# A change to a kernel

A Trainium2 kernel in raw Bass. Each change is traced through the code before it is run; then its result is given, and at the end why.

## The kernel

This version passes the check below. Parts that the changes do not touch are left out, as marked.

~~~python
from contextlib import ExitStack, nullcontext
from itertools import chain
import concourse.bass as bass
from concourse import mybir
ALU = mybir.AluOpType
ACT = mybir.ActivationFunctionType
F32 = mybir.dt.float32
F32R = mybir.dt.float32r
BF16 = mybir.dt.bfloat16
U32 = mybir.dt.uint32
AX = mybir.AxisListType.X
STAGES = ["moe0", "ret", "moe0", "bin", "attn", "bin", "moe2", "ssd2", "moe2", "moe3", "ssd3", "moe3"]
EPS = 1e-5
NT = 8
WP, GU = 1248, 736
CAP = 384
HALF = 4
MAIN = 256
# ... lines 19 to 33 left out
class Engine:
    def __init__(self, done, sure=False, e=None):
        self.e, self.done, self.last, self.seen, self.sure = e or Dry(), done, None, {}, sure
    def wait_ge(self, signal, *label):
        value = signal.at[label] if label and self.sure else signal.at.get(label, 0) if label else signal.n
        if value > self.seen.get(signal, 0):
            self.seen[signal] = value
            self.e.wait_ge(signal.sem, value)
    def then_inc(self, signal, *label, by=1):
        signal.n += by
        if label:
            signal.at[label] = signal.n
        if self.last is not None:
            self.last.then_inc(signal.sem, by)
        return self
    def frees(self, bank):
        bank.readers.append((self.done, self.done.n))
        return self
    def mark(self, *label):
        self.done.at[label] = self.done.n
    def mm(self, o, l, r, start, stop):
        self.last = self.e.matmul(o, l, r, start=start, stop=stop, skip_group_check=True)
        return self
# ... lines 57 to 59 left out
    def act(self, o, a, f, **kw):
        self.last = self.e.activation(o, a, f, **kw)
        return self
    def tt(self, o, a, b, op):
        self.last = self.e.tensor_tensor(o, a, b, op)
        return self
    def ts(self, o, a, s1, op0, s2=None, op1=None, **kw):
        self.last = self.e.tensor_scalar(o, a, s1, s2, op0, **(dict(kw, op1=op1) if op1 is not None else kw))
        return self
    def stt(self, o, a, s, b, op0, op1, **kw):
        self.last = self.e.scalar_tensor_tensor(out=o, in0=a, scalar=s, in1=b, op0=op0, op1=op1, **kw)
        return self
# ... lines 72 to 77 left out
    def copy(self, o, a):
        self.last = self.e.tensor_copy(o, a)
        return self
# ... lines 81 to 95 left out
    def memset(self, o, x):
        self.last = self.e.memset(o, x)
        return self
# ... lines 99 to 111 left out
        self.aps, self.uses, self.order, self.old = aps, {}, [], []
    def restart(self):
        self.old, self.order = self.order, []
    def take(self, pe, *key):
        k = len(self.order)
        b = Bank(k, self.aps[k % 8])
        self.order.append(b)
        self.uses[key] = b
        if k >= 8 and len(self.old) > k:
            assert self.old[k - 8].readers
            for signal, value in self.old[k - 8].readers:
                if value > pe.seen.get(signal, 0):
                    pe.seen[signal] = value
                    pe.e.wait_ge(signal.sem, value)
        return b.ap
    def of(self, *key):
        return self.uses[key]
# ... lines 129 to 140 left out
def build(nc, D, out):
    ctx = ExitStack()
    with ctx:
# ... lines 144 to 149 left out
        PE, V, A, G = (sig(n) for n in ("pe_done", "dve_done", "act_done", "pool_done"))
        banks = [ctx.enter_context(nc.psum_tensor(f"ps{i}", [128, 512], F32)) for i in range(8)]
        ps = Psum([b[:, :] for b in banks])
        X = sb("X", [128, NT, 256])
        cst = sb("cst", [128, 5, 128])
        ident, tri, stri, iota, stl = (cst[:, i, :] for i in range(5))
# ... lines 156 to 191 left out
        def W(*shape):
            return carve("work", shape)
        def rnd(a):
            for lo, hi, t in views[a.tensor.name]:
                if lo <= a.offset < hi:
                    ap = [list(x) for x in a.ap]
                    assert a.offset + sum((n - 1) * abs(st) for st, n in ap[1:]) < hi
                    ap[0][0] = hi - lo
                    return bass.AP(tensor=t, offset=a.offset - lo, ap=ap)
        def f32(a):
            return rnd(a).bitcast(F32)
# ... lines 203 to 211 left out
        def bc(ap, shape):
            return ap.to_broadcast(shape)
        wts, wdma = {}, {}
        def weights(key, names):
            wdma[key] = sig("w_" + key)
            todo = []
            for n, shape, bcast in names:
                wts[n] = carve("wt", shape)
                todo.append((wts[n], D[n].partition_broadcast(128) if bcast else D[n]))
            return todo
        def ssd_weights(key, di, nh, wg):
            return weights(key, [(key + "_wdt", (2, nh), 0), (key + "_wbc", (2, 256), 0), (key + "_cw", (di // 128 + 2, 4), 0),
                                 (key + "_cb", (di // 128 + 2,), 0), (key + "_nw", (di // 128,), 0),
                                 (key + "_dtb", (nh,), 1), (key + "_Al", (nh,), 1), (key + "_D", (nh,), 1)] + wg)
# ... lines 226 to 232 stand in the diff
                                       ("ret_Gx", (4, 68), 0), ("ret_nw", (2,), 0), ("ret_fw", (2,), 0),
                                       ("ret_fc1b", (8,), 0), ("ret_fc2b", (256,), 1)])
        wload["bin"] = weights("bin", [("bin_w", (2, 256), 0), ("bin_b", (256,), 1)])
        wload["attn"] = weights("attn", [("attn_wq", (2, 512), 0), ("attn_wk", (2, 512), 0), ("attn_wv", (2, 256), 0),
# ... lines 237 to 241 left out
        wload["moe2"] = weights("moe2", [("moe2_wr", (2, 8), 0), ("moe2_w", (8, 2, 256), 0), ("moe2_b", (256,), 0)])
        wload["ssd2"] = ssd_weights("ssd2", 512, 8, [("ssd2_wg", (3072,), 0)])
        def load_weights(sp, key):
            for a, src in wload[key]:
                sp.dma(a, src).then_inc(wdma[key], "all", by=16)
# ... lines 247 to 249 left out
        xe = nc.dram_tensor("xe", (ROWS, 256), F32).ap()
        ye = nc.dram_tensor("ye", (SLOTS, 256), F32).ap()
        ecap, zero = sb("ecap", [128, 288]), sb("zero", [128, 256])
        zeros = bc(zero[:, :].unsqueeze(1), [128, 32, 256])
# ... lines 254 to 280 left out
        def a_norm(a, step, si, t):
            if step == "na":
                a.wait_ge(V, "mv", si, t)
                a.act(lrs[:, 0, t:t + 1], lmv[:, t, 1:2], ACT.Sqrt, bias=epsc[:, 0:1]).then_inc(A, "sd", si, t)
# ... lines 285 to 481 left out
        def pe_half(pe, si, h, seg):
            n = HALF
            if seg == 0:
                wr = wts["moe0_wr"]
                b = ps.take(pe, "logit", si, h)
                pe.wait_ge(wdma["moe0"], "all")
# ... lines 488 to 506 left out
        def v_places(v, pos, sel, drop, limit):
            v.ts(R0.keep, pos, float(limit), ALU.is_lt).then_inc(V)
# ... lines 509 to 514 left out
        def v_rows(v, o):
# ... lines 516 to 519 left out
            v.ts(R0.pf, R0.topc[:, :, 0:6], -1.0, ALU.add).then_inc(V)
            v.wait_ge(V)
            v.copy(o, R0.pf)
        def v_half(v, si, h, seg):
# ... lines 524 to 542 left out
            elif seg == 3:
                v.wait_ge(V)
                v.tt(r.s, r.s2, bc(sm[:, 2, :].unsqueeze(2), [128, n, 32]), ALU.mult).then_inc(V)
# ... lines 546 to 548 left out
            elif seg == 4:
# ... lines 550 to 552 left out
                v.ts(sm[:, 1, :], sm[:, 1, :], 1e-20, ALU.add).then_inc(V)
# ... lines 554 to 559 left out
            elif seg == 5:
                v.wait_ge(V)
                v.ts(r.sel, r.s2, 0.0, ALU.is_lt).then_inc(V)
# ... lines 563 to 565 left out
                v.tt(r.cw, r.cw, bc(sm[:, 2, :].unsqueeze(2), [128, n, 32]), ALU.mult).then_inc(V)
            elif seg == 6:
                v.wait_ge(V)
                v.copy(r.selB, r.sel).then_inc(V)
                v.copy(r.preB[:, 0, :], r.base).then_inc(V)
# ... lines 571 to 574 left out
            elif seg == 8:
# ... lines 576 to 578 left out
                if h:
# ... lines 580 to 583 left out
                    v.ts(most, most, float(MAIN), ALU.is_gt).then_inc(V)
                    v.wait_ge(V)
                    v.copy(over, most).then_inc(V, "over", si)
                else:
                    v.tt(r.base, r.preB[:, n - 1, :], r.selB[:, n - 1, :], ALU.add).then_inc(V)
                v.wait_ge(s_ecap, "all")
                v.tt(r.code, pos, bc(ecap[:, 0:32].unsqueeze(1), [128, n, 32]), ALU.add).then_inc(V)
                v.wait_ge(V)
                v.tt(r.code, r.code, drop, ALU.subtract).then_inc(V)
# ... lines 593 to 607 left out
            elif seg == 17:
                v.ts(r.pf, r.pf, float(SLOTS - 1), ALU.min).then_inc(V)
# ... lines 610 to 612 left out
                v.copy(get[:, cs, :], r.pf).then_inc(V, "get", si, h)
# ... lines 614 to 617 left out
            if 17 <= seg < 23:
                v.wait_ge(V)
                v.tt(r.code, r.codes, bc(r.topc[:, :, seg - 17:seg - 16], [128, n, 32]), ALU.is_equal).then_inc(V)
# ... lines 621 to 625 left out
        def g_half(g, si, h, seg):
            if seg == 9 and h:
                g_overflow(g, si)
            if 9 <= seg < 17:
                t, rows = (seg - 9) // 2, R0.puts[:, half_tiles(1), :] if h else R0.putM
# ... lines 631 to 684 left out
        for si in (0, 2):
# ... lines 686 to 704 left out
        def pe_overflow(pe, si):
            o, m = OV[si], M0
            wgu, wd = parts(m.ow)
# ... lines 708 to 808 left out
        def pe_moe0(pe, si):
            for s in order[si]:
# ... lines 811 to 840 left out
                elif s[0] == "mid":
                    e = s[1]
                    hi, lo = M0.xT[e % 2]
# ... lines 844 to 859 left out
        def a_moe0(a, si):
            for s in order[si]:
# ... lines 862 to 886 left out
                elif s[0] == "mid":
                    e = s[1]
                    hi, lo = M0.aT[e % 2]
# ... lines 890 to 913 left out
        def v_moe0(v, si):
            for s in order[si]:
# ... lines 916 to 943 left out
                elif s[0] == "in":
                    e = s[1]
                    hi, lo = M0.xT[e % 2]
# ... lines 947 to 954 left out
                elif s[0] == "mid":
                    e = s[1]
                    hi, lo = M0.aT[e % 2]
# ... lines 958 to 981 left out
        def sp_rows(sp, si, e):
            rows = xe[e * CAP:e * CAP + MAIN, :].rearrange("(j p) d -> p j d", p=128)
            sp.dma(M0.xs[e % 4], rows).then_inc(s_xs[e % 4], si, e, by=16)
        def sp_moe0(sp, si):
# ... lines 986 to 995 left out
            for s in order[si]:
# ... lines 997 to 1011 left out
                elif s[0] == "out":
# ... lines 1013 to 1016 left out
                    rows = ye[e * CAP:e * CAP + MAIN, :].rearrange("(j p) d -> p j d", p=128)
# ... lines 1018 to 1037 left out
        M1.R, M1.t1 = W(4, 4, 17), W(4, 4, 17)
# ... lines 1039 to 1143 left out
        def a_ret(a, si):
            m_ = M1
            for s in order[si]:
# ... lines 1147 to 1201 left out
                elif s[0] == "fc1":
                    if t >= 2:
                        a.wait_ge(PE, "fc2", t - 2)
                    for g in range(2):
                        b = ps.of("fc1", t, g)
                        a.wait_ge(PE, "fc1", t, g)
                        for j in range(4):
                            f = 4 * g + j
                            a.act(m_.aT[t % 2][:, f, :], b.ap[:, cols(j)], ACT.Gelu_apprx_tanh,
                                  bias=wts["ret_fc1b"][:, f:f + 1]).then_inc(A, "gelu", t, g)
# ... lines 1212 to 1461 left out
        def a_attn(a, si):
# ... lines 1463 to 1472 left out
            for s in order[si]:
# ... lines 1474 to 1500 left out
                elif s[0] == "av":
# ... lines 1502 to 1505 left out
                    a.act(m_.oT[t % 2], b.ap.rearrange("p (m n) -> p m n", m=4), ACT.Copy).then_inc(A, "oT4", t).frees(b)
        def v_attn(v, si):
            m_ = M4
            imp, junk, col = m_.imp, m_.junk, m_.col
            for h in range(2):
                b = ps.of("imp", h)
                v.wait_ge(PE, "imp", h)
                v.ts(imp[:, h, :], b.ap, wts["attn_bi"][:, 0:1], ALU.add).then_inc(V).frees(b)
# ... lines 1514 to 1518 left out
                for j in range(4):
                    cj = col[:, h, j:j + 1]
                    v.ts(junk, imp[:, h, :], cj, ALU.is_ge, 0.0, ALU.add, accum_out=m_.cge[:, h, j:j + 1]).then_inc(V)
                    v.wait_ge(V)
                    v.ts(junk, imp[:, h, :], cj, ALU.is_gt, 0.0, ALU.add, accum_out=m_.cgt[:, h, j:j + 1]).then_inc(V)
# ... lines 1524 to 1531 left out
            v.ts(m_.cgt, m_.cgt, 31.5, ALU.is_lt).then_inc(V)
            v.ts(m_.cge, m_.cge, 102.5, ALU.is_lt).then_inc(V)
# ... lines 1534 to 1543 left out
            v.copy(m_.pos.rearrange("p a b -> p (a b)"), b.ap[:, 0:8]).then_inc(V)
            v.copy(m_.nb, b.ap[:, 16:18]).then_inc(V).frees(b)
            v.wait_ge(V)
            for h in range(2):
                v.ts(m_.vbc[:, h, :], iota, m_.nb[:, h:h + 1], ALU.is_lt).then_inc(V)
                v.ts(m_.vcol[:, h:h + 1], pidx[:, 0:1], m_.nb[:, h:h + 1], ALU.is_lt).then_inc(V)
# ... lines 1550 to 1554 left out
            v.copy(m_.hs[:, 1, :], b.ap[:, 0:256]).then_inc(V, "hs", 1).frees(b)
            v.wait_ge(G, "kv0")
            for m in range(4):
                b = ps.of("k", m)
                v.wait_ge(PE, "k", m)
                for r in range(4):
                    rs = slice(32 * r, 32 * r + 32)
                    v.stt(m_.kT[rs, :, m, r, :], b.ap[rs, 0:256].rearrange("p (a n) -> p a n", a=2),
                          wts["attn_bk"][rs, m:m + 1], m_.vbc[rs, :, :], ALU.add, ALU.mult).then_inc(V, "k", m)
                v.frees(b)
            for h in range(2):
# ... lines 1566 to 1568 left out
                v.tt(m_.vtmp, b.ap[:, 0:256], wts["attn_bv"], ALU.add).then_inc(V).frees(b)
# ... lines 1570 to 1574 left out
            for s in order[si]:
# ... lines 1576 to 1588 left out
                elif s[0] == "scale":
                    dn, rc = m_.dn[t % 4], m_.rc[t % 4]
                    v.wait_ge(A, "sums", t)
                    v.stt(dn, rc, 384.0, dn, ALU.mult, ALU.add).then_inc(V)
# ... lines 1593 to 1595 left out
                    for r in range(4):
                        p = m_.P[(4 * t + r) % 12]
                        v.tt(p, p, bc(rc[:, 4 * r:4 * r + 4].unsqueeze(2), [128, 4, 128]), ALU.mult).then_inc(V, "P", t, r)
# ... lines 1599 to 1603 left out
        def g_attn(g, si):
            for a in [M4.kT] + M4.vv:
                g.memset(a, 0.0).then_inc(G, "kv0")
            for s in order[si]:
                if s[0] == "av":
                    t = s[1]
                    g.wait_ge(V, "H", si, t)
                    g.tt(X[:, t, :], X[:, t, :], wts["attn_bo"], ALU.add).then_inc(G, "bo", t)
# ... lines 1612 to 1628 left out
        def v_chosen(v, r, K, gain, E):
            sm = r.sm
            v.wait_ge(V)
            if K > 1:
                v.red(sm[:, 1, :], r.top[:, :, 0:K], ALU.add).then_inc(V)
                v.wait_ge(V)
                v.ts(sm[:, 1, :], sm[:, 1, :], 1e-20, ALU.add).then_inc(V)
# ... lines 1636 to 1642 left out
            v.ts(r.sel, r.s2, 0.0, ALU.is_lt).then_inc(V)
# ... lines 1644 to 1646 left out
            if K > 1:
                v.tt(r.cw, r.cw, bc(sm[:, 2, :].unsqueeze(2), [128, NT, E]), ALU.mult).then_inc(V)
# ... lines 1649 to 1652 left out
        def a_halve(a, si, t):
            hi, lo = feature(t)
            a.wait_ge(hT_by(t), "hT", si, t)
            a.act(rnd(hi), lo, ACT.Copy).then_inc(A, "hh", si, t)
        def v_halve(v, si, t):
            hi, lo = feature(t)
            v.wait_ge(A, "hh", si, t)
            v.tt(rnd(lo), lo, f32(hi), ALU.subtract).then_inc(V, "hl", si, t)
# ... lines 1661 to 1688 left out
        def a_moe2(a, si):
            for e in range(8):
                a.act(rnd(M2.whi[:, e, :, :]), wts["moe2_w"][:, e, :, :], ACT.Copy).then_inc(A, "w", si, e)
# ... lines 1692 to 1698 left out
            a.act(M2.cT[0:8, 0:512], b.ap[0:8, :], ACT.Copy).then_inc(A, "cT", si, 0).frees(b)
            for s in order[si]:
                a_step(a, s)
        def v_moe2(v, si):
# ... lines 1703 to 1708 left out
            v.tt(r.s, lg, bc(r.sm[:, 0, :].unsqueeze(2), [128, NT, 8]), ALU.subtract).then_inc(V, "route", si).frees(b)
# ... lines 1710 to 1714 left out
            v.tt(r.s, r.s2, bc(r.sm[:, 2, :].unsqueeze(2), [128, NT, 8]), ALU.mult).then_inc(V)
# ... lines 1716 to 1725 left out
            v.copy(M2.cT[0:8, 512:1024], b.ap[0:8, :]).then_inc(V, "cT", si, 1).frees(b)
# ... lines 1727 to 1773 left out
        def a_split3(a, si, e):
# ... lines 1775 to 1777 left out
            a.act(rnd(M5.wh[e % 3]), ering[:, e % 4, :], ACT.Copy).then_inc(A, "w", si, e)
        def a_moe3(a, si):
# ... lines 1780 to 1787 left out
            for s in order[si]:
# ... lines 1789 to 1791 left out
                elif s[0] == "up":
                    e = s[1]
                    hi, lo = M5.aT[e % 2]
                    for h in range(2):
# ... lines 1796 to 1802 left out
                        a.act(rnd(hi[0:48, 1, cs]), lo[0:48, 1, cs], ACT.Copy).then_inc(A, "ah", 1, si, e, h)
                        a.wait_ge(V, "sw", 0, si, e, h)
                        a.act(rnd(hi[:, 0, cs]), lo[:, 0, cs], ACT.Copy).then_inc(A, "ah", 0, si, e, h)
        def v_moe3(v, si):
# ... lines 1807 to 1814 left out
            for s in order[si]:
                v_step(v, s)
                if s[0] == "up":
                    e = s[1]
                    hi, lo = M5.aT[e % 2]
                    for h in range(2):
# ... lines 1821 to 1826 left out
                        v.tt(rnd(lo[0:48, 1, cs]), lo[0:48, 1, cs], f32(hi[0:48, 1, cs]), ALU.subtract).then_inc(V)
                        v.wait_ge(A, "ah", 0, si, e, h)
                        v.tt(rnd(lo[:, 0, cs]), lo[:, 0, cs], f32(hi[:, 0, cs]), ALU.subtract).then_inc(V, "al", si, e, h)
# ... lines 1830 to 1843 left out
        def g_moe3(g, si):
            for pair in M5.aT:
                for part in pair:
                    g.memset(f32(part[:, 1, :]), 0.0).then_inc(G, "zero", si)
            for e in range(9):
                w = ering[:, e % 4, :]
                g.wait_ge(A, "w", si, e)
                g.tt(rnd(w), w, f32(M5.wh[e % 3]), ALU.subtract).then_inc(G, "w", si, e)
        def sp_expert3(sp, si, e):
            sp.dma(ering[:, e % 4, :], D["moe3_w"][e]).then_inc(esem[e % 4], si, e, by=16)
        def sp_moe3(sp, si):
            for s in (PE, V, A, G):
                sp.wait_ge(s, "end", si - 2 if STAGES[si - 1] == "moe2" else si - 1)
# ... lines 1857 to 1862 left out
        def ssd_buffers(key, di, nh):
# ... lines 1864 to 1868 left out
            def pick(*shape):
                n = 1
                for x in shape:
                    n *= x
                for r in room:
                    if r[1] + n <= WP:
                        r[1] += n
                        return shaped(r[0][:, r[1] - n:r[1]], shape)
                o = top["wt"]
                if o + n <= limit and not o < CUT < o + n:
                    return carve("wt", shape)
                if top["work"] + n <= NWORK:
                    return carve("work", shape)
                top["wt"] = max(o, CUT)
                return carve("wt", shape)
# ... lines 1884 to 1890 stand in the diff
                w = wts["ssd2_wg"]
                q.xz = [w[:, 0:2048].rearrange("p (c n) -> p c n", c=2)]
                q.out = [w[:, 2048:3072].rearrange("p (c n) -> p c n", c=4)]
            q.xt, q.sz = some(2, 4, 512), some(2, 4, 512)
            q.xc, q.yacc = pick(4, 512), pick(NT, 256)
            q.BT, q.CT = some(2, 2, 512)
            q.Btok, q.STm = some(2, 2, 4, 128)
# ... lines 1898 to 1907 stand in the diff
            return q
        SSD = {"ssd2": ssd_buffers("ssd2", 512, 8)}
        assert top["wt"] <= early_end
        SSD["ssd3"] = ssd_buffers("ssd3", 4096, 64)
        s_xz, s_wo = [sig(f"xz_in{i}") for i in range(2)], [sig(f"wo_in{i}") for i in range(2)]
        def ssd_order(si):
            q = SSD[STAGES[si]]
            todo, begun = [], set()
            def front(j):
                for seg in range(7):
                    todo.append(("front", j, seg))
# ... lines 1919 to 1925 stand in the diff
                if q.jobs[j][0] == q.ng - 1:
                    for seg in (5, 6):
                        yield
                        todo.append(("unit", j, c4, seg))
                    yield from after(todo, si, 4 * q.jobs[j][1] + c4, begun)
            def bc_steps(b):
                for seg in range(3):
                    todo.append(("bc", b, seg))
# ... lines 1934 to 1979 left out
        def fl(a):
            return a.rearrange("p t h -> p (t h)")
        def v8(a):
            return a.rearrange("p (h d) -> p h d", d=64)
        def half_cols(b):
            return slice(b * 512, b * 512 + 512)
        def state_of(j, c4):
            return 3 * j + c4
        def unit_of(m):
            return m // 3 * 4 + m % 3
        def pe_bc(pe, si, q, b_, seg):
            key = q.key
            if seg == 0:
                need_hT(pe, si, range(4 * b_, 4 * b_ + 4))
                for i in range(2):
# ... lines 1995 to 1997 left out
                    pe.then_inc(PE, "bc", si, b_, i)
# ... lines 1999 to 2008 left out
        def a_bc(a, si, q, b_, seg):
# ... lines 2010 to 2014 left out
            elif seg == 1:
                a.wait_ge(V, "conv", "bc", si, b_, 0)
                a.act(q.BT[:, b_, :], q.BT[:, b_, :], ACT.Silu).then_inc(A)
                a.wait_ge(V, "conv", "bc", si, b_, 1)
# ... lines 2019 to 2024 left out
        def v_bc(v, si, q, b_, seg):
            if seg == 0:
                for i, dst in ((0, q.BT), (1, q.CT)):
                    v_conv(v, si, q, ("bc", si, b_, i), q.nc4 + i, dst[:, b_, :])
                v.wait_ge(PE, "bc", si, b_, 1)
# ... lines 2030 to 2037 left out
        def a_conv(a, si, q, done, key, ci, o):
            b = ps.of(*key)
            a.wait_ge(done, *key)
            a.act(o, b.ap, ACT.Identity, scale=wts[q.key + "_cw"][:, ci, 3:4], bias=wts[q.key + "_cb"][:, ci:ci + 1])
            a.then_inc(A, "conv", *key)
        def v_conv(v, si, q, key, ci, o):
            b = ps.of(*key)
            v.wait_ge(A, "conv", *key)
            for s in (1, 2, 3):
                v.stt(o[:, s:512], b.ap[:, 0:512 - s], wts[q.key + "_cw"][:, ci, 3 - s:4 - s], o[:, s:512], ALU.mult, ALU.add)
                v.then_inc(V, "conv", *key)
                if s < 3:
                    v.wait_ge(V)
# ... lines 2051 to 2056 stand in the diff
                pe.wait_ge(V, "x_split", si, g)
                for t in range(4 * b_, 4 * b_ + 4):
                    pe.wait_ge(V, "hl", si, t)
# ... lines 2060 to 2063 left out
            for name, c4 in {4: (("z", 0), ("z", 1)), 5: (("xt", 0), ("z", 2), ("z", 3), ("xt", 1)),
# ... lines 2065 to 2070 left out
                else:
                    pe.wait_ge(A, "xc", si, j, 1)
                    for i in range(4):
                        pe.tr(b[:, cols(i)], q.xc[:, i, cols(c4)], ident)
                pe.then_inc(PE, name, si, j, c4)
# ... lines 2076 to 2081 stand in the diff
                a_conv(a, si, q, PE, ("xq", si, j, seg), g * 4 + seg, q.xc[:, seg, :])
                if seg == 2:
                    a.wait_ge(V, "conv", "xq", si, j, 1)
# ... lines 2085 to 2092 left out
            for name, c4 in {4: (("z", 0), ("z", 1)), 5: (("xt", 0), ("z", 2), ("z", 3), ("split", 0), ("xt", 1)),
# ... lines 2094 to 2102 left out
                else:
                    if j >= 2:
                        a.wait_ge(G, "xd", si, 4 * (j - 2) + 3)
                    a.act(q.xt[j % 2][:, c4, :], b.ap, ACT.Copy)
                a.then_inc(A, name, si, j, c4).frees(b)
            if seg == 6 and b_ == 0:
                wo, hi, nw = q.out[g % 2], q.wohi[g % 2], wts[q.key + "_nw"]
# ... lines 2110 to 2116 left out
        def a_split_x(a, si, q, g):
# ... lines 2118 to 2121 left out
            a.act(rnd(q.xhi), q.xz[g % 2][:, :, 0:512], ACT.Copy).then_inc(A, "x_split", si, g)
        def a_split_z(a, si, q, g):
            if g:
                a.wait_ge(PE, "z", si, 2 * g - 1, 3)
            if q.key == "ssd3":
                a.wait_ge(s_xz[g % 2], "in", g)
            a.act(rnd(q.zhi), q.xz[g % 2][:, :, 512:1024], ACT.Copy).then_inc(A, "z_split", si, g)
        def v_split(v, si, q, g, name):
            w = q.xz[g % 2][:, :, 0:512] if name == "x_split" else q.xz[g % 2][:, :, 512:1024]
            v.wait_ge(A, name, si, g)
            v.tt(rnd(w), w, f32(q.xhi if name == "x_split" else q.zhi), ALU.subtract).then_inc(V, name, si, g)
# ... lines 2133 to 2138 stand in the diff
                v_split(v, si, q, g + 1, "x_split")
            elif seg == 5 and last:
                v_split(v, si, q, g + 1, "z_split")
            elif seg == 6 and b_ == 0:
                wo, hi, nw = q.out[g % 2], q.wohi[g % 2], wts[q.key + "_nw"]
                v.wait_ge(A, "o_split", si, g)
                for i in range(4):
                    v.stt(rnd(wo[:, i, :]), wo[:, i, :], nw[:, g * 4 + i:g * 4 + i + 1], f32(hi[:, i, :]), ALU.mult, ALU.subtract)
                    v.then_inc(V, "o_split", si, g)
        def pe_unit(pe, si, q, j, c4, seg):
            (g, b_), n = q.jobs[j], 4 * j + c4
# ... lines 2150 to 2159 stand in the diff
                    pe.wait_ge(V, "S", si, n - 1)
                    pe.mm(b, q.CT[:, b_, cols(c4)], q.st[state_of(j, c4 - 1) % 2], True, True).then_inc(PE, "off", si, n)
                if c4 < 3:
                    b = ps.take(pe, "S", si, n)
                    pe.wait_ge(G, "xw", si, n)
                    pe.wait_ge(A, "Btok", si, b_)
                    pe.mm(b, q.Btok[:, b_, c4, :], q.xw[state_of(j, c4) % 2], True, True).then_inc(PE, "S", si, n)
                b = ps.take(pe, "y", si, n)
                pe.wait_ge(V, "W", si, n)
# ... lines 2169 to 2186 left out
        def a_unit(a, si, q, j, c4, seg):
            (g, b_), n, t = q.jobs[j], 4 * j + c4, 4 * q.jobs[j][1] + c4
            if seg == 1:
                if n >= 2:
                    a.wait_ge(PE, "y", si, n - 2)
                for u in range(2):
                    b = ps.of("E", si, n, u)
                    a.wait_ge(PE, "E", si, n, u)
                    a.act(q.E[n % 2][:, 4 * u:4 * u + 4, :], b.ap.rearrange("p (h n) -> p h n", h=4), ACT.Exp)
                    a.then_inc(A, "E", si, n, u).frees(b)
            elif seg == 3:
# ... lines 2198 to 2201 left out
                a.act(rnd(q.h[n % 2]), b.ap, ACT.Copy).then_inc(A, "h", si, n)
                a.act(y, y, ACT.Square, accum_out=q.ssq[:, t, g:g + 1]).then_inc(A, "ssq", si, n)
            elif seg == 5:
                a.wait_ge(V, "ssq", si, t)
                a.act(q.rs[:, 1, t:t + 1], q.rs[:, 0, t:t + 1], ACT.Sqrt, bias=epsc[:, 0:1], scale=1.0 / q.di)
                a.then_inc(A, "rms", si, t)
        def v_unit(v, si, q, j, c4, seg):
            (g, b_), n, t = q.jobs[j], 4 * j + c4, 4 * q.jobs[j][1] + c4
            heads, y = slice(g * 8, g * 8 + 8), q.y[n % 2]
            if seg == 1:
# ... lines 2212 to 2218 stand in the diff
                    v.wait_ge(A, "ssq", si, n - 2)
                if c4 > 0:
                    b = ps.of("off", si, n)
                    v.wait_ge(PE, "off", si, n)
                    v.tt(v8(y), v8(b.ap), bc(q.ec[:, t, heads].unsqueeze(2), [128, 8, 64]), ALU.mult)
                    v.then_inc(V).frees(b)
                    v.wait_ge(V)
                    v.wait_ge(G, "xd", si, n)
# ... lines 2227 to 2242 stand in the diff
                v.wait_ge(PE, "y", si, n)
                if c4 > 0:
                    v.wait_ge(V, "y1", si, n)
                    v.tt(y, y, b.ap, ALU.add).then_inc(V, "y2", si, n).frees(b)
                else:
                    v.wait_ge(G, "xd", si, n)
                    v.tt(y, b.ap, q.xd, ALU.add).then_inc(V, "y2", si, n).frees(b)
# ... lines 2250 to 2252 left out
            elif seg == 3:
# ... lines 2254 to 2257 left out
                v.tt(rnd(q.hl[n % 2]), b.ap, f32(q.h[n % 2]), ALU.subtract).then_inc(V, "hl2", si, n).frees(b)
            elif seg == 4:
                b = ps.of("wo", si, n)
                v.wait_ge(PE, "wo", si, n)
                if g == 0:
                    v.copy(q.yacc[:, t, :], b.ap[:, 0:256]).then_inc(V, "yacc", si, t).frees(b)
# ... lines 2264 to 2270 left out
            elif seg == 6:
                v.wait_ge(A, "rms", si, t)
                v.rcp(q.rs[:, 2, t:t + 1], q.rs[:, 1, t:t + 1]).then_inc(V)
                v.wait_ge(V)
                v.stt(X[:, t, :], q.yacc[:, t, :], q.rs[:, 2, t:t + 1], X[:, t, :], ALU.mult, ALU.add).then_inc(V, "X", si, t)
# ... lines 2276 to 2290 stand in the diff
                    g_.wait_ge(PE, "y", si, n - 2)
                g_.tt(v8(q.xq[n % 2]), x, bc(q.dt[:, t, heads].unsqueeze(2), [128, 8, 64]), ALU.mult).then_inc(G, "xq", si, n)
                if c4 < 3:
                    m = state_of(j, c4)
                    if m >= 2:
                        g_.wait_ge(PE, "S", si, unit_of(m - 2))
                    g_.tt(v8(q.xw[m % 2]), x, bc(q.wd[:, t, heads].unsqueeze(2), [128, 8, 64]), ALU.mult)
                    g_.then_inc(G, "xw", si, n)
# ... lines 2299 to 2304 stand in the diff
        def pe_ssd(pe, si):
            q = SSD[STAGES[si]]
            for s in order[si]:
                pe_step(pe, s)
                if s[0] == "dt":
                    b = ps.take(pe, "dt", si)
                    for t in range(NT):
                        need_hT(pe, si, [t])
                        for c in range(2):
                            pe.mm(b[:, t * q.nh:(t + 1) * q.nh], hT[:, c, cols(t)], wts[q.key + "_wdt"][:, c, :], c == 0, c == 1)
                    pe.then_inc(PE, "dt", si)
                elif s[0] == "cum":
                    b = ps.take(pe, "cum", si)
                    pe.wait_ge(V, "dA", si)
                    pe.mm(b[:, 0:q.n8], tri, fl(q.dA), True, True).then_inc(PE, "cum", si)
                    b = ps.take(pe, "all", si)
                    pe.mm(b[:, 0:q.n8], ones[:, :], fl(q.dA), True, True).then_inc(PE, "all", si)
# ... lines 2322 to 2329 left out
        def a_ssd(a, si):
            q = SSD[STAGES[si]]
            for s in order[si]:
# ... lines 2333 to 2337 left out
                elif s[0] == "softplus":
                    a.wait_ge(V, "dtr", si)
                    a.act(q.cum, q.dtr, ACT.Abs).then_inc(A)
                    a.wait_ge(A)
                    a.act(q.ec, q.cum, ACT.Exp, scale=-1.0).then_inc(A)
                    a.act(q.nA, wts[q.key + "_Al"], ACT.Exp).then_inc(A)
                elif s[0] == "dA":
                    a.wait_ge(A)
                    a.act(q.cum, q.ec, ACT.Ln, bias=ones[:, 0:1]).then_inc(A, "ln", si)
                elif s[0] == "cum":
                    b = ps.of("all", si)
                    a.wait_ge(V, "cum", si)
                    a.act(q.ec, q.cum, ACT.Exp).then_inc(A)
                    a.wait_ge(V, "end-cum", si)
                    a.act(fl(q.cd), b.ap[:, 0:q.n8], ACT.Exp).then_inc(A).frees(b)
                    a.act(q.wd, q.wd, ACT.Exp).then_inc(A, "wd", si)
# ... lines 2354 to 2357 left out
                elif s[0] == "front":
# ... lines 2359 to 2361 left out
        def v_ssd(v, si):
            q = SSD[STAGES[si]]
            for s in order[si]:
                v_step(v, s)
                if s[0] in ("x_split", "z_split"):
                    v_split(v, si, q, s[1], s[0])
                elif s[0] == "softplus":
                    b = ps.of("dt", si)
                    v.wait_ge(PE, "dt", si)
                    v.tt(q.dtr, b.ap[:, 0:q.n8].rearrange("p (t h) -> p t h", h=q.nh),
                         bc(wts[q.key + "_dtb"].unsqueeze(1), [128, NT, q.nh]), ALU.add).then_inc(V, "dtr", si).frees(b)
                elif s[0] == "dA":
                    v.wait_ge(A, "ln", si)
# ... lines 2375 to 2385 stand in the diff
                    v.copy(fl(q.cum), b1.ap[:, 0:q.n8]).then_inc(V, "cum", si).frees(b1)
                    v.wait_ge(V)
                    v.tt(fl(q.wd), b2.ap[:, 0:q.n8], fl(q.cum), ALU.subtract).then_inc(V, "end-cum", si).frees(b2)
                    v.wait_ge(A, "wd", si)
                    v.tt(q.wd, q.wd, q.dt, ALU.mult).then_inc(V, "wd", si)
                elif s[0] == "ready":
                    ready(v, si)
                elif s[0] == "bc":
                    v_bc(v, si, q, *s[1:])
                elif s[0] == "front":
                    v_front(v, si, q, *s[1:])
                elif s[0] == "unit":
# ... lines 2398 to 2406 stand in the diff
            src = D["ssd3_wg"][g][:, 0:2048].rearrange("p (c n) -> p c n", c=2)
            sp.dma(q.xz[g % 2], src).then_inc(s_xz[g % 2], "in", g, by=16)
        def sp_wo(sp, q, g):
            src = D["ssd3_wg"][g][:, 2048:3072].rearrange("p (c n) -> p c n", c=4)
            sp.dma(q.out[g % 2], src).then_inc(s_wo[g % 2], "in", g, by=16)
        def sp_ssd(sp, si):
            q = SSD[STAGES[si]]
            if q.key == "ssd2":
# ... lines 2415 to 2431 left out
        by_name = {"moe0": moe0_order, "ret": ret_order, "bin": bin_order, "attn": attn_order, "moe2": moe2_order,
                   "moe3": moe3_order, "ssd2": ssd_order, "ssd3": ssd_order}
        order = [by_name[name](si) for si, name in enumerate(STAGES)]
        begin = first_order()
        def enter(e, si):
# ... lines 2437 to 2442 stand in the diff
            for s in begin:
                pe_step(pe, s)
            pe.mark("end", -1)
            run = {"moe0": pe_moe0, "ret": pe_ret, "bin": pe_bin, "attn": pe_attn, "moe2": pe_moe2, "moe3": pe_moe3,
                   "ssd2": pe_ssd, "ssd3": pe_ssd}
            for si, name in enumerate(STAGES):
# ... lines 2449 to 2451 left out
        def vector(v):
# ... lines 2453 to 2456 left out
            v.wait_ge(s_cst, "all")
            v.copy(striB, stri).then_inc(V, "begin")
# ... lines 2459 to 2467 left out
        def scalar(a):
            a.wait_ge(s_cst, "all")
# ... lines 2470 to 2479 left out
        def gpsimd(g):
            g.wait_ge(s_cst, "all")
# ... lines 2482 to 2491 left out
        def sync(sp):
            sp.dma(cst[:, :, :], D["cst"]).then_inc(s_cst, "all", by=16)
            sp.dma(pidx[:, :], D["pidx"]).then_inc(s_cst, "all", by=16)
            sp.dma(X[:, :, :], D["L0_attn_x"]).then_inc(s_x, "X", by=16)
            sp.dma(ecap[:, :], D["ecap"]).then_inc(s_ecap, "all", by=16)
# ... lines 2497 to 2500 left out
            for i in range(NJ):
                sp.dma(slot_rows(xe, i), zeros).then_inc(s_fill, "in", by=16)
            sp.dma(slot_rows(ye, NJ), zeros).then_inc(s_yfill, "in", by=16)
# ... lines 2504 to 2512 left out
            for t in range(NT):
                sp.wait_ge(V, "X", len(STAGES) - 1, t)
                sp.dma(od[:, t, :], X[:, t, :]).then_inc(s_out, "all", by=16)
            sp.wait_ge(s_out, "all")
# ... lines 2517 to 2540 left out
def tables():
    import numpy as np
    p = np.arange(128)
    c = {}
    c["cst"] = np.stack([np.eye(128), p[:, None] <= p[None, :], p[:, None] < p[None, :],
                         np.broadcast_to(p[None, :], (128, 128)),
                         p[:, None] > p[None, :]], 1).astype(np.float32)
    own = (np.arange(8)[None, :, None] * 128 + p[:, None, None]) * 32 + np.arange(32)
# ... lines 2549 to 2554 stand in the diff
    pos = np.arange(512, dtype=np.float32)
    arg = (pos[:, None] * ang[None, :]).astype(np.float64)
    cos, sin = np.cos(arg), np.sin(arg)
    dec = np.log1p(-(2.0 ** (-5.0 - np.arange(16))))
    i = np.arange(512)
# ... lines 2560 to 2570 left out
    G = np.zeros((128, 4, 4))
# ... lines 2572 to 2576 left out
def layout(I):
    import numpy as np
    o = dict(tables())
    def rows(w):
# ... lines 2581 to 2629 left out
    for key, pre, di, nh, wi, wo in (("ssd2", "L2_attn_", 512, 8, "W_in", "W_out"),
                                     ("ssd3", "L3_attn_", 4096, 64, "in_proj_w", "out_proj_w")):
# ... lines 2632 to 2658 left out
~~~

## The check

Each version is built for the chip and then run in the instruction-level simulator with its race detector on. The run must end, and the outputs must be finite and agree with the reference within bounds. A version can fail by a data race, a semaphore race, a deadlock, NaN or inf, wrong values, a read of memory that it has not written, or a refusal by the build. The simulator fills memory that was never written with NaN and refuses most reads of bytes that still belong to an earlier tile.

## Change 1, to the kernel above

~~~diff
--- before.py
+++ after.py
@@ -226,7 +226,7 @@
         wload = {}
         wload["moe0"] = weights("moe0", [("moe0_wr", (2, 32), 0)])
         wload["moe3"] = weights("moe3", [("moe3_wr", (2, 8), 0)])
-        wload["ssd3"] = ssd_weights("ssd3", 4096, 64, [])
+        wload["ssd3"] = ssd_weights("ssd3", 4096, 64, [("scan_c", (14,), 0)])
         mark = top["wt"]
         wload["ret"] = weights("ret", [("ret_wqkvg", (2, 1024), 0), ("ret_ow", (2, 256), 0), ("ret_fc1", (2, 1024), 0),
                                        ("ret_fc2", (8, 256), 0), ("ret_cos", (4, 512), 0), ("ret_sin", (4, 512), 0),
@@ -1884,7 +1884,7 @@
             def some(n, *shape):
                 return [pick(*shape) for _ in range(n)]
             q.key, q.di, q.nh, q.ng, q.nc4 = key, di, nh, ng, di // 128
-            q.dtr, q.dt, q.dA, q.cum, q.ec, q.wd, q.cd, q.dAh, q.dAl = some(9, NT, nh)
+            q.dtr, q.dt, q.dA, q.cum, q.ec, q.wd, q.cd = some(7, NT, nh)
             if key == "ssd3":
                 q.xz, q.out = some(2, 2, 1024), some(2, 4, 256)
             else:
@@ -1898,10 +1898,11 @@
             q.xhi, q.zhi = some(2, 2, 512)
             q.wohi = some(2, 4, 256)
             q.E = some(2, 8, 128)
-            q.M = some(4, 4, 128)
+            q.R, q.L, q.T = some(2, 8, 128), some(2, 4, 128), some(2, 128)
+            q.hi, q.ca, q.cb, q.dA4 = some(4, 128)
             q.st, q.y, q.h, q.hl, q.xq, q.xw = (some(2, 512) for _ in range(6))
-            q.xd = pick(512)
-            q.stl, q.nA = pick(128), pick(nh)
+            q.xd = q.cum.rearrange("p t h -> p (t h)") if nh == 64 else pick(512)
+            q.nA = pick(nh)
             q.ssq, q.rs = pick(NT, ng), pick(3, NT)
             q.jobs = [(g, b) for g in range(ng) for b in range(2)]
             q.n8 = NT * nh
@@ -1919,7 +1920,7 @@
                     if seg < 6:
                         yield
             def unit(j, c4):
-                for seg in range(4):
+                for seg in range(1, 4):
                     todo.append(("unit", j, c4, seg))
                     yield
                 todo.append(("unit", j, c4, 4))
@@ -2051,6 +2052,10 @@
             v.frees(b)
         def pe_front(pe, si, q, j, seg):
             g, b_ = q.jobs[j]
+            if seg == 3:
+                b = ps.take(pe, "cumT", si, j)
+                pe.wait_ge(A, "dA4", si, j)
+                pe.mm(b[:, 0:128], q.dA4, tri, True, True).then_inc(PE, "cumT", si, j)
             wx, wz = q.xz[g % 2][:, :, 0:512], q.xz[g % 2][:, :, 512:1024]
             for i in {0: (0,), 1: (1,), 2: (2,), 3: (3,)}.get(seg, ()):
                 b = ps.take(pe, "xq", si, j, i)
@@ -2076,6 +2081,22 @@
         def a_front(a, si, q, j, seg):
             g, b_ = q.jobs[j]
             last = b_ == 1 and g + 1 < q.ng
+            if seg == 2:
+                four = q.dA[:, 4 * b_:4 * b_ + 4, g * 8:g * 8 + 8]
+                a.wait_ge(V, "dA", si)
+                if j:
+                    a.wait_ge(PE, "cumT", si, j - 1)
+                a.act(q.dA4.rearrange("p (i r h) -> p i r h", i=4, r=4), bc(four.unsqueeze(2), [128, 4, 4, 8]), ACT.Copy)
+                a.then_inc(A, "dA4", si, j)
+            elif seg == 3:
+                b, sc = ps.of("cumT", si, j), wts["scan_c"]
+                if j:
+                    a.wait_ge(V, "L", si, j - 1)
+                a.wait_ge(PE, "cumT", si, j)
+                a.act(rnd(q.hi), b.ap[:, 0:128], ACT.Copy).then_inc(A)
+                a.act(q.ca, b.ap[:, 0:128], ACT.Identity, scale=sc[:, 0:1], bias=sc[:, 1:2]).then_inc(A)
+                a.act(q.cb, b.ap[:, 0:128], ACT.Identity, scale=sc[:, 3:4], bias=sc[:, 4:5])
+                a.then_inc(A, "cumT", si, j).frees(b)
             if seg < 4:
                 if j:
                     a.wait_ge(PE, "xt", si, j - 1, 3)
@@ -2133,6 +2154,19 @@
         def v_front(v, si, q, j, seg):
             g, b_ = q.jobs[j]
             last = b_ == 1 and g + 1 < q.ng
+            if seg == 3:
+                sc, L = wts["scan_c"], q.L[j % 2]
+                v.wait_ge(A, "cumT", si, j)
+                if j >= 2:
+                    v.wait_ge(G, "R", si, j - 2)
+                    v.wait_ge(PE, "E", si, 4 * (j - 2) + 3, 1)
+                else:
+                    v.wait_ge(G, "L", si)
+                v.stt(rnd(q.T[j % 2]), f32(q.hi), sc[:, 2:3], q.ca, ALU.mult, ALU.add).then_inc(V, "T", si, j)
+                for i in range(4):
+                    rows = slice(32 * i, 32 * i + 32)
+                    v.stt(rnd(L)[rows, i, :], f32(q.hi)[rows, :], sc[rows, 5:6], q.cb[rows, :], ALU.mult, ALU.add)
+                    v.then_inc(V, "L", si, j)
             if seg < 4:
                 v_conv(v, si, q, ("xq", si, j, seg), g * 4 + seg, q.xc[:, seg, :])
             if seg == 3 and last:
@@ -2150,10 +2184,10 @@
             if seg == 1:
                 for u in range(2):
                     b = ps.take(pe, "E", si, n, u)
-                    pe.wait_ge(G, "M", si, n, u)
-                    for i in range(2):
-                        pe.mm(b, rnd(q.stl), rnd(q.M[2 * u + i].rearrange("p h n -> p (h n)")), i == 0, i == 1)
-                    pe.then_inc(PE, "E", si, n, u)
+                    pe.wait_ge(V, "L", si, j)
+                    pe.wait_ge(G, "R", si, j)
+                    pe.mm(b, rnd(q.L[j % 2][:, c4, :]), rnd(q.R[j % 2][:, 4 * u:4 * u + 4, :].rearrange("p h n -> p (h n)")),
+                          True, True).then_inc(PE, "E", si, n, u)
             elif seg == 2:
                 if c4 > 0:
                     b = ps.take(pe, "off", si, n)
@@ -2212,7 +2246,7 @@
                 E = q.E[n % 2]
                 v.wait_ge(A, "E", si, n, 1)
                 v.wait_ge(V, "BC", si, b_)
-                v.tt(E, E, bc(q.STm[:, b_, c4, :].unsqueeze(1), [128, 8, 128]), ALU.mult).then_inc(V, "W", si, n)
+                v.stt(E, E, 1.0, bc(q.STm[:, b_, c4, :].unsqueeze(1), [128, 8, 128]), ALU.min, ALU.mult).then_inc(V, "W", si, n)
             elif seg == 2:
                 if n >= 2:
                     v.wait_ge(PE, "yT", si, n - 2)
@@ -2227,16 +2261,14 @@
                     v.tt(y, y, q.xd, ALU.add).then_inc(V, "y1", si, n)
                 if c4 < 3:
                     b, m = ps.of("S", si, n), state_of(j, c4)
-                    new, old = q.st[m % 2], q.st[(m + 1) % 2]
+                    new = q.st[m % 2]
                     if m >= 2:
                         v.wait_ge(PE, "off", si, unit_of(m - 2) + 1)
                     if c4 == 0:
                         v.wait_ge(PE, "S", si, n)
                         v.copy(new, b.ap).then_inc(V, "S", si, n).frees(b)
                     else:
-                        v.wait_ge(V, "S", si, n - 1)
-                        v.tt(v8(new), v8(old), bc(q.cd[:, t, heads].unsqueeze(2), [128, 8, 64]), ALU.mult).then_inc(V)
-                        v.wait_ge(V)
+                        v.wait_ge(G, "state", si, n)
                         v.wait_ge(PE, "S", si, n)
                         v.tt(new, new, b.ap, ALU.add).then_inc(V, "S", si, n).frees(b)
                 b = ps.of("y", si, n)
@@ -2276,15 +2308,7 @@
         def g_unit(g_, si, q, j, c4, seg):
             (g, b_), n, t = q.jobs[j], 4 * j + c4, 4 * q.jobs[j][1] + c4
             heads = slice(g * 8, g * 8 + 8)
-            if seg == 0:
-                for u in range(2):
-                    if n:
-                        g_.wait_ge(PE, "E", si, n - 1, u)
-                    for i, part in enumerate((q.dAh, q.dAl)):
-                        four = f32(part[:, t, g * 8 + 4 * u:g * 8 + 4 * u + 4])
-                        g_.tt(rnd(q.M[2 * u + i]), bc(tri.unsqueeze(1), [128, 4, 128]), bc(four.unsqueeze(2), [128, 4, 128]),
-                              ALU.mult).then_inc(G, "M", si, n, u)
-            elif seg == 1:
+            if seg == 1:
                 x = v8(q.xt[j % 2][:, c4, :])
                 g_.wait_ge(A, "xt", si, j, c4)
                 if n >= 2:
@@ -2299,6 +2323,20 @@
                 if n:
                     g_.wait_ge(V, "y2", si, n - 1)
                 g_.tt(v8(q.xd), x, bc(wts[q.key + "_D"][:, heads].unsqueeze(2), [128, 8, 64]), ALU.mult).then_inc(G, "xd", si, n)
+            elif seg == 2 and 0 < c4 < 3:
+                m = state_of(j, c4)
+                new, old = q.st[m % 2], q.st[(m + 1) % 2]
+                g_.wait_ge(V, "S", si, n - 1)
+                if m >= 2:
+                    g_.wait_ge(PE, "off", si, unit_of(m - 2) + 1)
+                g_.tt(v8(new), v8(old), bc(q.cd[:, t, heads].unsqueeze(2), [128, 8, 64]), ALU.mult).then_inc(G, "state", si, n)
+        def g_front(g, si, q, j, seg):
+            if seg == 3:
+                if j >= 2:
+                    g.wait_ge(PE, "E", si, 4 * (j - 2) + 3, 1)
+                g.wait_ge(V, "T", si, j)
+                g.tt(rnd(q.R[j % 2]), bc(wts["scan_c"][:, 6:14].unsqueeze(2), [128, 8, 128]),
+                     bc(f32(q.T[j % 2]).unsqueeze(1), [128, 8, 128]), ALU.mult).then_inc(G, "R", si, j)
         def ready(e, si):
             e.wait_ge(A, "wd", si)
             e.wait_ge(V, "wd", si)
@@ -2375,11 +2413,6 @@
                     v.stt(q.dt, q.dtr, 0.0, q.cum, ALU.max, ALU.add).then_inc(V)
                     v.wait_ge(V)
                     v.stt(q.dA, q.dt, -1.0, bc(q.nA.unsqueeze(1), [128, NT, q.nh]), ALU.mult, ALU.mult).then_inc(V, "dA", si)
-                    v.copy(rnd(q.stl), stl).then_inc(V)
-                    v.wait_ge(V)
-                    v.copy(rnd(fl(q.dAh)), fl(q.dA)).then_inc(V)
-                    v.wait_ge(V)
-                    v.tt(rnd(fl(q.dAl)), fl(q.dA), f32(fl(q.dAh)), ALU.subtract).then_inc(V)
                 elif s[0] == "cum":
                     b1, b2 = ps.of("cum", si), ps.of("all", si)
                     v.wait_ge(PE, "all", si)
@@ -2398,9 +2431,13 @@
                     v_unit(v, si, q, *s[1:])
         def g_ssd(g, si):
             q = SSD[STAGES[si]]
+            for L in q.L:
+                g.memset(f32(L), 0.0).then_inc(G, "L", si)
             for s in order[si]:
                 if s[0] == "ready":
                     ready(g, si)
+                elif s[0] == "front":
+                    g_front(g, si, q, *s[1:])
                 elif s[0] == "unit":
                     g_unit(g, si, q, *s[1:])
         def sp_xz(sp, q, g):
@@ -2437,6 +2474,8 @@
             for s in (PE, V, A, G):
                 e.wait_ge(s, "end", si - 1)
             e.wait_ge(wdma[STAGES[si]], "all")
+            if STAGES[si] == "ssd2":
+                e.wait_ge(wdma["ssd3"], "all")
         def tensor(pe):
             pe.wait_ge(s_cst, "all")
             pe.wait_ge(V, "begin")
@@ -2549,6 +2588,12 @@
     c["ecap"] = np.concatenate([np.broadcast_to(np.arange(32) * CAP + 1, (128, 32)),
                                 SLOTS + 1 + own.reshape(128, 256)], 1).astype(np.float32)
     c["pidx"] = p[:, None].astype(np.float32)
+    r, sc = p % 32, np.zeros((128, 14))
+    hi, lo, one, neg = r < 8, (r >= 8) & (r < 16), r >= 16, (r >= 16) & (r < 24)
+    sc[:, 0], sc[:, 1], sc[:, 2] = lo, one, hi * 1.0 - lo
+    sc[:, 3], sc[:, 4], sc[:, 5] = -1.0 * (r >= 24), r < 16, 1.0 * (r >= 24) - neg
+    sc[:, 6:14] = r[:, None] % 8 == np.arange(8)
+    c["scan_c"] = sc.astype(np.float32)
     tok = np.arange(4)[None, :, None] * 128 + p[:, None, None]
     c["before"] = (np.arange(512)[None, None, :] < tok).astype(np.float32)
     ang = np.repeat(1.0 / 10000.0 ** np.linspace(0.0, 1.0, 8), 2).astype(np.float32)
~~~

### Trace

1. The hunks in order.
 - `wload["ssd3"]` gains `scan_c` (14 words), carved below `mark`.
 - `q.dAh`, `q.dAl` go. `q.M` and `q.stl` become `R`, `L`, `T`, `hi`, `ca`, `cb`, `dA4`. For nh 64, `q.xd` aliases `q.cum`.
 - Unit seg 0 leaves the order.
 - `pe_front` seg 3 takes one new PSUM bank, "cumT".
 - `a_front` seg 2 writes `dA4`; seg 3 writes `hi`, `ca`, `cb`.
 - `v_front` seg 3 writes `T` and four row blocks of `L`.
 - `pe_unit` seg 1 uses one product per E bank.
 - `v_unit` seg 1 gains a `min`; in seg 2 the state scaling moves to G.
 - `g_unit` loses seg 0 and gains seg 2. `g_front` is new, and `g_ssd` memsets `L`.
 - `v_ssd` drops the dA split. `enter` waits for "ssd3" weights at ssd2. `tables` makes `scan_c`.

2. Does the new algebra give the old exponent? Old: `stl` (k > s) times `tri` (k <= t) gives the sum of dA over s<k<=t, which is cum[t]-cum[s]. New: `dA4` column 32i+8r+h holds dA of tile 4b+i, head h, so `mm(b[:, 0:128], q.dA4, tri)` puts cum[t] on row 32i+8r+h. Rows with p%32:
 - 0..7: sc0=0, sc1=0, sc2=1, so T=hi; sc4=1, so L=1.
 - 8..15: sc0=1, sc2=-1, so T=cum-hi; L=1.
 - 16..23: sc1=1, so T=1; sc5=-1, so L=-hi.
 - 24..31: T=1; sc3=-1, sc5=1, so L=hi-cum.
 R = (r%8==h)*T. The contraction gives hi_t + lo_t - hi_s - lo_s. `L[:, c4, :]` is nonzero only on rows 32*c4..32*c4+31, so other tiles' rows of R drop out. The value matches.

3. What of t<s? The exponent was 0 there; now it is positive and Exp may reach inf. `v.stt(E, E, 1.0, ..., ALU.min, ALU.mult)` makes 1 of it before the product with STm. The old code had E=1 there, so STm has to carry the mask already. A zero factor therefore meets 1, not inf. For t>=s, E is at most 1 up to rounding. Whether inf occurs in the intermediate depends on input sizes that are not printed; none propagates.

4. Rounding: the ones and selectors are exact; hi is rounded by A, and T and L are rounded on write. cumT is a plain F32 product.

5. `dA4` hazards. A waits `V "dA"`, and for j>0 `PE "cumT", j-1` before overwriting. PE waits `A "dA4", j`. Job 0 has no earlier reader. The last job (15 for ssd3) waits on cumT 14. The operand is [128,4,4,8], three free dims. Closed by those two waits.

6. `hi`, `ca`, `cb` are single. A waits `V "L", si, j-1`. That label is set by the fourth increment, and V is FIFO, so T and all four L writes of j-1 have completed. V waits `A "cumT"`, attached to the third act, after hi and ca. The bank is freed at that count, and V never reads it.

7. `T[j%2]`: V waits `G "R", j-2`, its only reader. `L[j%2]`: V waits PE "E" of unit 4(j-2)+3, half 1, the last matmul of that job; MATMULs complete in program order, so the earlier ones are done too. For j 0 and 1, V waits `G "L"`, whose label is at the second memset. j=2 writes L[0] after unit 3; j=15 waits for unit 55. `R[j%2]` has the same PE wait on G plus `V "T"`. PE waits both "L" and "R" for j. Each is covered.

8. Operand rules. `rnd(L)[rows, i, :]` slices partitions after `rnd`, so the offset test in `rnd` sees the unsliced tensor. out, hi, sc and cb all start at 32i, so no inputs in different quadrants; the Trainium skill's page on VectorE ties the hang to inputs starting in different quadrants. G touches only SBUF in R, state and memset. Only A reads the cumT bank.

9. State on G. For c4=1,2, G waits `V "S", n-1` (old is complete), and with m>=2 `PE "off", unit_of(m-2)+1`. Job 1, c4=1: m=4, m-2=2, unit_of(2)+1=3, the reader of state 2. V waits `G "state", n` before adding. Job 1, c4=0: V copies over st[1], which held state 1, read by G for state 2; V had waited on that "state" at n=2. Closed on V's side too. `q.cd` is written by A before "wd", which `ready(g)` awaits.

10. Can V and G wait in a circle there? V at unit n seg 2 needs G xd (seg 1) and G state n (seg 2); G state n needs V "S" of n-1, earlier in V's order. No circle.

11. The removed seg 0 took `wait PE "E", n-1` off G. What leaned on it? xq has `PE "y", n-2`, xw has `PE "S"`, xd has `V "y2", n-1`, and xt reuse has `G "xd"`. Nothing else printed needed it. The printed code shows pe, a and v units beginning at seg 1, so no seg 0 work is lost there.

12. `q.xd` over `q.cum` (8*64=512 words): the readers of cum are A's Exp into ec and V's `end-cum` subtract. `ready` waits `A "wd"` and `V "wd"`, both later in their FIFO queues. The dA-time uses are earlier still. The alias is safe; at nh 8 xd stays separate.

13. Space. ssd3: -1024 (dAh, dAl), +1792 (3840 against 2048), -512 xd, -128 stl, net +128 words, plus 14. ssd2: -128+1792-128, net +1536 words. The totals in the regions cannot be formed, as NWORK and the rooms are left out.

14. Deadlock: within front seg 3 the chain runs PE, A, V, G, and each hop looks to the same or an earlier step. Front j needs E of job j-2, plausible under interleaving with units of j-1. Two orders are not printed: whether step "dA" precedes `("front", 0, 2)`, where A now waits V "dA", and whether the "ssd3" weights are issued before ssd2 ends. scan_c lies below `mark` beside moe0 and moe3, apart from the blocks carved after `mark`. Neither can be decided from the lines.

15. PSUM: one extra take per job, freed by A in the same step as written. `take` waits for the readers of the bank eight back, so the shift is followed automatically.

16. Weighing: no printed access is unordered and the algebra holds. The riskiest new access is V's rewrite of `L[j%2]`, closed by `v.wait_ge(PE, "E", si, 4 * (j - 2) + 3, 1)`. What remains is the hidden step order, space and overflow in Exp. A pass is expected.

Verdict before the run: it passes the check (chance of passing: 73 in 100).

### Result

The version produced NaN or inf.

~~~text
NonfiniteError: dt.float32@ps0_set:[[512, 128], [1, 512]]_acted has 4691 nonfinite elements, 7.15789794921875%
~~~

## Trying a fix

Step 3 found it: 4691 of 128*512 `ps0` values, 7.158%, turn nonfinite under ScalarE, most likely in Exp into `q.E`. `ALU.min` with 1.0 comes after Exp. A repair must cap the exponent at 0 first; capping each bank on V keeps the single product and needs no mask product.

~~~diff
--- before.py
+++ after.py
@@ -2227,4 +2227,5 @@
                     b = ps.of("E", si, n, u)
                     a.wait_ge(PE, "E", si, n, u)
+                    a.wait_ge(V, "Ecap", si, n, u)
                     a.act(q.E[n % 2][:, 4 * u:4 * u + 4, :], b.ap.rearrange("p (h n) -> p h n", h=4), ACT.Exp)
                     a.then_inc(A, "E", si, n, u).frees(b)
@@ -2245,4 +2246,8 @@
             if seg == 1:
                 E = q.E[n % 2]
+                for u in range(2):
+                    b = ps.of("E", si, n, u)
+                    v.wait_ge(PE, "E", si, n, u)
+                    v.ts(b.ap, b.ap, 0.0, ALU.min).then_inc(V, "Ecap", si, n, u)
                 v.wait_ge(A, "E", si, n, 1)
                 v.wait_ge(V, "BC", si, b_)
~~~

With each bank capped at 0 before A reads it, Exp stays at or below 1, and entries with t>=s keep their value. V waits for PE, A waits for V, and A's count still frees the bank, so V's access is covered too. V caps both halves before it waits for A, so no circle forms. No space is added. What remains is a second fault, in accuracy or in the hidden order, that the first one hid. Chance of passing: 83 in 100.

The patched version passed the check.

The pass confirms that the nonfinite values came from positive exponents under Exp; the patched version was not run on a chip. The patch removes the nonfinite values that the check refuses. It bounds on the bank what the `ALU.min` after Exp already bounded, so the values that reach the product with `STm` should stay as they were up to rounding: it quiets the check rather than mends a wrong output. "Step 3 found it" goes too far: the step named the inf but dismissed it with "none propagates". A's Exp no longer starts on PE's count alone but waits for two new V instructions per unit. The later `ALU.min` in `v.stt` is now redundant and could go.

## Why change 1 failed

An exponent must be bounded before Exp, because a nonfinite result of an activation fails even when a later line would absorb it; that rule comes from the message. Before the change, the `tri`-masked `q.M` held the exponent at 0 for t<s.

On a chip, the min would likely turn inf into 1 and a masked `STm` would zero it, so only the checker objects. This was not run.

The trace in hindsight. Step 3 went wrong in its conclusion. It derived the positive exponent, then closed the matter with "none propagates", as if only a nonfinite value reaching an output counts. The check lists NaN or inf among the failures, apart from its demand that the outputs be finite.

The step also left the size open as not printed and made no estimate. The code gives dt as a softplus and A as `ACT.Exp` of `_Al`. With both arguments near 0, one step of dA is about 0.69, and 127 steps reach about 88, just under the limit of fp32 exp (about 88.7). Larger values pass it. The added `ALU.min` was itself a sign that values above 1 were expected after Exp.

Step 16 listed overflow in Exp among what remained, yet it ranked the rewrite of `L` as the riskiest access and kept the pass. The space counts in step 13 and the wait chains of steps 5 to 10 stand on recount, and the patched version passed with them unchanged.

To carry over. When a change replaces a masked sum in an exponent by a difference of cumulative sums, bound the exponent on the masked side before Exp. A clamp after Exp does not help where intermediates are checked.
